# Output-store handshake on the sync queue, and removal of unused semaphores, in a hand-synchronised fused cross-attention and quantised-FFN kernel

A Trainium2 kernel in raw Bass, reviewed for correctness before it was run.

## The reference

~~~python
import numpy as np
import jax
import jax.numpy as jnp
def _softmax(x, axis=-1):
    return jax.nn.softmax(x, axis=axis)
def _gelu(x):
    return jax.nn.gelu(x, approximate=True)
def _silu(x):
    return jax.nn.silu(x)
def _sigmoid(x):
    return jax.nn.sigmoid(x)
def _layernorm(x, axis=-1, eps=1e-05):
    m = jnp.mean(x, axis=axis, keepdims=True)
    v = jnp.var(x, axis=axis, keepdims=True)
    return (x - m) / jnp.sqrt(v + eps)
def _scatter_add(tgt, idx, src, axis=0):
    return tgt.at[idx].add(src)
def _segment_sum(src, seg, n):
    return jax.ops.segment_sum(src, seg, n)
kernel_name = 'mk_flamingo_gated_d1_seqx_r4_5f0d0f'
def setup_inputs(seed: int=0):
    np.random.seed(seed)
    _w = jnp.asarray
    def _rec_inputs():
        import jax
        import jax.numpy as jnp
        _rk = jax.random.key(seed)
        x = 0.0002279 + 0.9999 * jax.random.normal(jax.random.fold_in(_rk, 1), (32, 112, 256), jnp.float32)
        _lenS = 112 - jax.random.randint(jax.random.fold_in(_rk, 7), (32,), 0, max(1, 112 // 4) + 1, jnp.int32)
        _lenS2 = 375 - jax.random.randint(jax.random.fold_in(_rk, 8), (32,), 0, max(1, 375 // 4) + 1, jnp.int32)
        _ctx_1024P = jax.random.normal(jax.random.fold_in(_rk, 11), (32, 16, 256), jnp.float32)
        _ctx_1024c = jax.random.dirichlet(jax.random.fold_in(_rk, 511), 0.3 * jnp.ones((16,), jnp.float32), (32, 375))
        _ctx_1024t = jnp.einsum('bsk,bkd->bsd', _ctx_1024c, _ctx_1024P)
        _ctx_1024t = _ctx_1024t * jax.lax.rsqrt(jnp.mean(jnp.square(_ctx_1024t)) + 1e-12) * 0.953939
        ctx_1024 = -0.000392918 + 0.999932 * (_ctx_1024t + 0.3 * jax.random.normal(jax.random.fold_in(_rk, 611), (32, 375, 256), jnp.float32))
        fside_Bx16_0 = 0.119436 + 0.907674 * jax.random.normal(jax.random.fold_in(_rk, 12), (32, 16), jnp.float32)
        _g = jax.random.normal(jax.random.fold_in(_rk, 9001), (2, 1), jnp.float32)
        _g = jnp.sign(_g) * jnp.maximum(jnp.abs(_g), 1.0) + (_g == 0) * 1.0
        g_xattn = _g[0]
        g_ffn = _g[1]
        return (x, ctx_1024, fside_Bx16_0, g_xattn, g_ffn)
    x, ctx_1024, fside_Bx16_0, g_xattn, g_ffn = _rec_inputs()
    def _L0_xattn_setup():
        import jax, jax.numpy as jnp
        import numpy as np
        DIM = 256
        HEADS = 16
        DIM_HEAD = 64
        INNER = HEADS * DIM_HEAD
        EPS = 1e-05
        def layernorm(x, w, b):
            mu = jnp.mean(x, axis=-1, keepdims=True)
            var = jnp.mean(jnp.square(x - mu), axis=-1, keepdims=True)
            return (x - mu) * jax.lax.rsqrt(var + EPS) * w + b
        key = jax.random.key(seed)
        ks = jax.random.split(key, 9)
        b, n1, n2 = (4, 1024, 64)
        x = jax.random.normal(ks[0], (b, n1, DIM), dtype=jnp.float32)
        latents = jax.random.normal(ks[1], (b, n2, DIM), dtype=jnp.float32)
        shift = jax.random.normal(ks[2], (b, HEADS), dtype=jnp.float32)
        scale = jax.random.normal(ks[3], (b, HEADS), dtype=jnp.float32)
        s = 1.0 / np.sqrt(DIM)
        Wq = jax.random.normal(ks[4], (DIM, INNER), dtype=jnp.float32) * s
        Wkv = jax.random.normal(ks[5], (DIM, 2 * INNER), dtype=jnp.float32) * s
        Wout = jax.random.normal(ks[6], (INNER, DIM), dtype=jnp.float32) * (1.0 / np.sqrt(INNER))
        ln1_w = jnp.ones((DIM,), jnp.float32)
        ln1_b = jnp.zeros((DIM,), jnp.float32)
        ln2_w = jnp.ones((DIM,), jnp.float32)
        ln2_b = jnp.zeros((DIM,), jnp.float32)
        return {'x': x, 'latents': latents, 'shift': shift, 'scale': scale, 'ln1_w': ln1_w, 'ln1_b': ln1_b, 'ln2_w': ln2_w, 'ln2_b': ln2_b, 'Wq': Wq, 'Wkv': Wkv, 'Wout': Wout}
    _L0_xattn_all = _L0_xattn_setup()
    _L0_xattn_in = {k: v for k, v in _L0_xattn_all.items() if k in ('ln1_w', 'ln1_b', 'ln2_w', 'ln2_b', 'Wq', 'Wkv', 'Wout')}
    del _L0_xattn_all
    def _L0_ffn_setup():
        import jax, jax.numpy as jnp
        import numpy as np
        EPS = 1e-05
        def rmsnorm(x):
            return x * jax.lax.rsqrt(jnp.mean(x * x, axis=-1, keepdims=True) + EPS)
        def act_quant(x):
            scale = 127.0 / jnp.clip(jnp.max(jnp.abs(x), axis=-1, keepdims=True), 1e-05)
            q = jnp.clip(jnp.round(x * scale), -128.0, 127.0) / scale
            return x + jax.lax.stop_gradient(q - x)
        def weight_quant(w):
            scale = 1.0 / jnp.clip(jnp.mean(jnp.abs(w)), 1e-05)
            q = jnp.clip(jnp.round(w * scale), -1.0, 1.0) / scale
            return w + jax.lax.stop_gradient(q - w)
        def bitlinear(x, w, b):
            xq = act_quant(rmsnorm(x))
            wq = weight_quant(w)
            return jnp.einsum('bsd,fd->bsf', xq, wq) + b
        key = jax.random.key(seed)
        k0, k1, k2 = jax.random.split(key, 3)
        B, S, D, F = (2, 2048, 256, 1024)
        x = jax.random.normal(k0, (B, S, D), dtype=jnp.float32)
        w1 = jax.random.normal(k1, (F, D), dtype=jnp.float32) * (1.0 / np.sqrt(D))
        b1 = jnp.zeros((F,), dtype=jnp.float32)
        w2 = jax.random.normal(k2, (D, F), dtype=jnp.float32) * (1.0 / np.sqrt(F))
        b2 = jnp.zeros((D,), dtype=jnp.float32)
        return {'x': x, 'w1': w1, 'b1': b1, 'w2': w2, 'b2': b2}
    _L0_ffn_all = _L0_ffn_setup()
    _L0_ffn_in = {k: v for k, v in _L0_ffn_all.items() if k in ('w1', 'b1', 'w2', 'b2')}
    del _L0_ffn_all
    return {'x': x, 'ctx_1024': ctx_1024, 'fside_Bx16_0': fside_Bx16_0, 'g_xattn': g_xattn, 'g_ffn': g_ffn, 'L0_xattn_ln1_w': _L0_xattn_in['ln1_w'], 'L0_xattn_ln1_b': _L0_xattn_in['ln1_b'], 'L0_xattn_ln2_w': _L0_xattn_in['ln2_w'], 'L0_xattn_ln2_b': _L0_xattn_in['ln2_b'], 'L0_xattn_Wq': _L0_xattn_in['Wq'], 'L0_xattn_Wkv': _L0_xattn_in['Wkv'], 'L0_xattn_Wout': _L0_xattn_in['Wout'], 'L0_ffn_w1': _L0_ffn_in['w1'], 'L0_ffn_b1': _L0_ffn_in['b1'], 'L0_ffn_w2': _L0_ffn_in['w2'], 'L0_ffn_b2': _L0_ffn_in['b2']}
def reference(x, ctx_1024, fside_Bx16_0, g_xattn, g_ffn, L0_xattn_ln1_w, L0_xattn_ln1_b, L0_xattn_ln2_w, L0_xattn_ln2_b, L0_xattn_Wq, L0_xattn_Wkv, L0_xattn_Wout, L0_ffn_w1, L0_ffn_b1, L0_ffn_w2, L0_ffn_b2):
    import jax
    import jax.numpy as jnp
    def _L0_xattn_ref(x, latents, shift, scale, ln1_w, ln1_b, ln2_w, ln2_b, Wq, Wkv, Wout):
        import jax, jax.numpy as jnp
        import numpy as np
        DIM = 256
        HEADS = 16
        DIM_HEAD = 64
        INNER = HEADS * DIM_HEAD
        EPS = 1e-05
        def layernorm(x, w, b):
            mu = jnp.mean(x, axis=-1, keepdims=True)
            var = jnp.mean(jnp.square(x - mu), axis=-1, keepdims=True)
            return (x - mu) * jax.lax.rsqrt(var + EPS) * w + b
        b = x.shape[0]
        xn = layernorm(x, ln1_w, ln1_b)
        ln = layernorm(latents, ln2_w, ln2_b)
        q = ln @ Wq
        kv = xn @ Wkv
        k, v = jnp.split(kv, 2, axis=-1)
        q = q.reshape(b, -1, HEADS, DIM_HEAD)
        k = k.reshape(b, -1, HEADS, DIM_HEAD)
        v = v.reshape(b, -1, HEADS, DIM_HEAD)
        q = q * (1.0 + scale[:, None, :, None]) + shift[:, None, :, None]
        attn_scale = DIM_HEAD ** (-0.5)
        qk = jnp.einsum('bihd,bjhd->bhij', q.astype(jnp.float32), k.astype(jnp.float32)) * attn_scale
        attn = jax.nn.softmax(qk, axis=-1).astype(v.dtype)
        out = jnp.einsum('bhij,bjhd->bihd', attn, v)
        out = out.reshape(b, -1, INNER)
        return out @ Wout
    def _L0_ffn_ref(x, w1, b1, w2, b2):
        import jax, jax.numpy as jnp
        import numpy as np
        EPS = 1e-05
        def rmsnorm(x):
            return x * jax.lax.rsqrt(jnp.mean(x * x, axis=-1, keepdims=True) + EPS)
        def act_quant(x):
            scale = 127.0 / jnp.clip(jnp.max(jnp.abs(x), axis=-1, keepdims=True), 1e-05)
            q = jnp.clip(jnp.round(x * scale), -128.0, 127.0) / scale
            return x + jax.lax.stop_gradient(q - x)
        def weight_quant(w):
            scale = 1.0 / jnp.clip(jnp.mean(jnp.abs(w)), 1e-05)
            q = jnp.clip(jnp.round(w * scale), -1.0, 1.0) / scale
            return w + jax.lax.stop_gradient(q - w)
        def bitlinear(x, w, b):
            xq = act_quant(rmsnorm(x))
            wq = weight_quant(w)
            return jnp.einsum('bsd,fd->bsf', xq, wq) + b
        h = bitlinear(x, w1, b1)
        h = jax.nn.gelu(h, approximate=False)
        return bitlinear(h, w2, b2)
    x = x + jnp.tanh(g_xattn[0]) * _L0_xattn_ref(ctx_1024, _layernorm(x, axis=-1), fside_Bx16_0, fside_Bx16_0, L0_xattn_ln1_w, L0_xattn_ln1_b, L0_xattn_ln2_w, L0_xattn_ln2_b, L0_xattn_Wq, L0_xattn_Wkv, L0_xattn_Wout)
    x = x + jnp.tanh(g_ffn[0]) * _L0_ffn_ref(_layernorm(x, axis=-1), L0_ffn_w1, L0_ffn_b1, L0_ffn_w2, L0_ffn_b2)
    return x
_drawn_inputs = setup_inputs
def setup_inputs(seed=0):
    import zlib
    import numpy as np
    out = dict(_drawn_inputs(seed))
    spreads = {'L0_xattn_ln1_w': (1.0, 0.2),
     'L0_xattn_ln1_b': (0.0, 0.1),
     'L0_xattn_ln2_w': (1.0, 0.2),
     'L0_xattn_ln2_b': (0.0, 0.32),
     'L0_ffn_b1': (0.0, 0.1),
     'L0_ffn_b2': (0.0, 0.1)}
    factors = {}
    for name, (base, spread) in spreads.items():
        noise = np.random.default_rng([zlib.crc32(name.encode()), seed]).standard_normal(out[name].shape)
        drawn = base * np.exp(spread * noise) if base else spread * noise
        out[name] = jnp.asarray(drawn.astype(out[name].dtype))
    for name, factor in factors.items():
        out[name] = (out[name] * factor).astype(out[name].dtype)
    return out
~~~

## The kernel before

This version deadlocked:

~~~text
DeadlockException: Deadlock detected!
simulate(): machine quiescent with 13 timeline(s) still parked — deadlock:
  core 0 I-1622: parked on SemWait { wait: SyncWait { sync_type: semaphore, id: 110, ant_name: Some("y_stored"), wait_mode: sem_ge_reg, wait_value: None, wait_reg: Some("DVE_tmp_1618") }, receive_overhead_ns: 11 }
  core 0 I-231: parked on SemWait { wait: SyncWait { sync_type: semaphore, id: 128, ant_name: Some("ctx_stats"), wait_mode: sem_ge_reg, wait_value: None, wait_reg: Some("Pool_tmp_228") }, receive_overhead_ns: 35 }
  core 0 I-232: parked on DeviceAcquire { device: Engine { engine: Pool, component: WAIT_STAGE }, role: OTHER, parts: DeviceParts { mask: 65535, mode: 0 } }
  core 0 I-234: parked on DeviceAcquire { device: Engine { engine: Pool, component: WAIT_STAGE }, role: OTHER, parts: DeviceParts { mask: 65535, mode: 0 } }
  core 0 I-235: parked on DeviceAcquire { device: Engine { engine: Pool, component: WAIT_STAGE }, role: OTHER, parts: DeviceParts { mask: 65535, mode: 0 } }
  core 0 I-236: parked on DeviceAcquire { device: Engine { engine: Pool, component: WAIT_STAGE }, role: OTHER, parts: DeviceParts { mask: 65535, mode: 0 } }
  core 0 I-4157: parked on SemWait { wait: SyncWait { sync_type: semaphore, id: 152, ant_name: Some("o_normed"), wait_mode: sem_ge_reg, wait_value: None, wait_reg: Some("PE_tmp_4153") }, receive_overhead_ns: 12 }
[cut]
~~~

~~~python
import concourse.bass as bass
from concourse import mybir
F32 = mybir.dt.float32
F16 = mybir.dt.float16
ALU = mybir.AluOpType
ACT = mybir.ActivationFunctionType
X = mybir.AxisListType.X
B, SQ, D = 32, 112, 256
SK, H, DH = 375, 16, 64
INNER = H * DH
FF = 1024
P = 128
KC = D // P
IC = INNER // P
TT, TP = 3, SK // 3
HALF = 512
QPAD = 128
EPS = 1e-5
W_SCALE = 64.0
ROUND = 1.5 * 2 ** 23
QMAX = 127.0
PAIRS = H // 2
SLOTS = PAIRS
JOBS = [
    (0, "V00", 0), (0, "V01", 0), (0, "K0", 1),
    (1, "V02", 0), (1, "HT", -2), (1, "K1", 1), (1, "F2", -2),
    (2, "V10", 0), (2, "K2", 1),
    (3, "V11", 0), (3, "K3", 1), (3, "O0", -1), (3, "O1", -1),
    (4, "V12", 0), (4, "K4", 1), (4, "Q0", 1), (4, "WO", -1),
    (5, "K5", 1),
    (6, "XT", -1), (6, "K6", 1), (6, "F0", -1), (6, "F1", -1),
    (7, "Q1", 1), (7, "K7", 1), (7, "Z0", 2), (7, "Z1", 2), (7, "ZX", 2),
]
WORK_BANKS = 3
assert len(JOBS) % WORK_BANKS == 0
USES = len(JOBS) // WORK_BANKS
INDEX = {name: n for n, (_, name, _) in enumerate(JOBS)}
FIRST, LAST = -2, B + 1
LOOP = (3, B - 3)
def bank_of(name):
    return INDEX[name] % WORK_BANKS
def alive(batch):
    return not isinstance(batch, int) or 0 <= batch < B
def uses_until(it, name):
    if not isinstance(it, int):
        return (it - LOOP[0]) * USES + uses_until(LOOP[0], name)
    j = INDEX[name]
    n = sum(alive(t + off) for t in range(FIRST, it) for m, (_, _, off) in enumerate(JOBS)
            if m % WORK_BANKS == j % WORK_BANKS)
    return n + sum(alive(it + JOBS[m][2]) for m in range(j % WORK_BANKS, j + 1, WORK_BANKS))
def iterations(eng, body, between=None):
    for it in range(FIRST, LOOP[0]):
        body(it)
        if between:
            between(it)
    with eng.Fori(LOOP[0], LOOP[1]) as it:
        body(it)
    for it in range(LOOP[1], LAST + 1):
        body(it)
def build(nc, x, ctx, fside, g_x, g_f, ln1w, ln1b, ln2w, ln2b, wq, wkv, wout, w1, b1, w2, b2, out):
    from contextlib import ExitStack
    with ExitStack() as st:
        def sb(name, shape, dt=F32):
            return st.enter_context(nc.sbuf_tensor(name, shape, dt))
        def sem(name):
            return st.enter_context(nc.semaphore(name))
        wkv_f, wq_f, wout_f = sb("wkv_f", [P, KC, 2 * INNER]), sb("wq_f", [P, KC, INNER]), sb("wout_f", [P, IC, D])
        w1_f, w2_f = sb("w1_f", [P, KC, FF]), sb("w2_f", [P, FF // P, D])
        wkv_h, wkv_l = sb("wkv_h", [P, KC, 2 * INNER], F16), sb("wkv_l", [P, KC, 2 * INNER], F16)
        wq_h, wq_l = sb("wq_h", [P, KC, INNER], F16), sb("wq_l", [P, KC, INNER], F16)
        wout_h, wout_l = sb("wout_h", [P, IC, D], F16), sb("wout_l", [P, IC, D], F16)
        w1_t, w2_t = sb("w1_t", [P, KC, FF], F16), sb("w2_t", [P, FF // P, D], F16)
        ident, ident_h = sb("ident", [P, P]), sb("ident_h", [P, P], F16)
        ones, minus_half = sb("ones", [P, P]), sb("minus_half", [P, 4])
        lnw1, lnb1, lnw2, lnb2 = (sb(n, [P, KC]) for n in ("lnw1", "lnb1", "lnw2", "lnb2"))
        side, side_mul, side_add = (sb(n, [P, B, IC]) for n in ("side", "side_mul", "side_add"))
        gates, tanh_x, tanh_f = sb("gates", [P, 2]), sb("tanh_x", [P, 1]), sb("tanh_f", [P, 1])
        tanh_xs = sb("tanh_xs", [P, 1])
        b1_row, b2_row = sb("b1_row", [SQ, FF]), sb("b2_row", [SQ, D])
        w_abs, w_mean, w_inv = sb("w_abs", [P, 2]), sb("w_mean", [P, 2]), sb("w_inv", [P, 2])
        ctx_in, ctx_n = sb("ctx_in", [TP, TT, D]), sb("ctx_n", [TP, TT, D])
        x_in, x_n = sb("x_in", [SQ, D]), sb("x_n", [SQ, D])
        ctx_bn, ctx_mv, ctx_ve, ctx_rs = sb("ctx_bn", [TP, TT, 6]), sb("ctx_mv", [TP, TT, 2]), sb("ctx_ve", [TP, TT]), sb("ctx_rs", [TP, TT])
        x_bn, x_mv, x_ve, x_rs = sb("x_bn", [SQ, 6]), sb("x_mv", [SQ, 2]), sb("x_ve", [SQ, 1]), sb("x_rs", [SQ, 1])
        zf, zxf = sb("zf", [P, KC, SK]), sb("zxf", [P, KC, SQ])
        z_flat = sb("z", [P, 2 * KC * SK], F16)
        zv_flat = sb("zv", [P, 2 * KC * SK], F16)
        z, zv = (t[:].rearrange("p (a c t) -> p a c t", a=2, c=KC) for t in (z_flat, zv_flat))
        zx = sb("zx", [P, 2, KC, SQ], F16)
        k_h, k_l = sb("k_h", [P, IC, SK], F16), sb("k_l", [P, IC, SK], F16)
        v_h, v_l = sb("v_h", [TP, TT, INNER], F16), sb("v_l", [TP, TT, INNER], F16)
        q_f = sb("q_f", [P, IC // 2, SQ])
        q_h, q_l = sb("q_h", [P, IC, SQ], F16), sb("q_l", [P, IC, SQ], F16)
        neg_max, row_sum, row_inv = sb("neg_max", [SQ, 2]), sb("row_sum", [SQ, H]), sb("row_inv", [SQ, H])
        prob = sb("prob", [SQ, 2, SK])
        pt_h, pt_l = sb("pt_h", [TP, 2, 2, TT, QPAD], F16), sb("pt_l", [TP, 2, 2, TT, QPAD], F16)
        attn = sb("attn", [SQ, INNER])
        ot_h, ot_l = sb("ot_h", [P, IC, SQ], F16), sb("ot_l", [P, IC, SQ], F16)
        x_res, x1, x1_b2 = sb("x_res", [SQ, D]), sb("x1", [SQ, D]), sb("x1_b2", [SQ, D])
        x1_bn, x1_mv, x1_ve, x1_c = sb("x1_bn", [SQ, 6]), sb("x1_mv", [SQ, 2]), sb("x1_ve", [SQ, 1]), sb("x1_c", [SQ, 1])
        xc, xq = sb("xc", [SQ, D]), sb("xq", [SQ, D], F16)
        amax1, clip1, inv1, qs1, deq1 = (sb(n, [SQ, 1]) for n in ("amax1", "clip1", "inv1", "qs1", "deq1"))
        xqt = sb("xqt", [P, KC, SQ], F16)
        hid, hid_g, hid_r = sb("hid", [SQ, FF]), sb("hid_g", [SQ, FF]), sb("hid_r", [SQ, FF])
        hid_q = sb("hid_q", [SQ, FF], F16)
        ssq, inv_ff, eps_col, g_ms, g_ve, g_rs = (sb(n, [SQ, 1]) for n in ("ssq", "inv_ff", "eps_col", "g_ms", "g_ve", "g_rs"))
        amax2, clip2, inv2, qs2, deq2, deq2t = (sb(n, [SQ, 1]) for n in ("amax2", "clip2", "inv2", "qs2", "deq2", "deq2t"))
        hqt = sb("hqt", [P, FF // P, SQ], F16)
        y = sb("y", [SQ, D])
        ps_s = st.enter_context(nc.psum_tensor("ps_s", [P, 2, HALF], F32))
        ps_t = st.enter_context(nc.psum_tensor("ps_t", [P, 2, HALF], F32))
        ps_o = st.enter_context(nc.psum_tensor("ps_o", [P, HALF], F32))
        work = st.enter_context(nc.psum_tensor("work", [P, WORK_BANKS, HALF], F32))
        wk_in, wv_in, wq_in, wout_in, w1_in, w2_in, small_in = (sem(n) for n in ("wk_in", "wv_in", "wq_in", "wout_in", "w1_in", "w2_in", "small_in"))
        ctx_loaded, x_loaded, res_loaded, y_stored = (sem(n) for n in ("ctx_loaded", "x_loaded", "res_loaded", "y_stored"))
        consts_ready, gates_ready, side_ready, abs_ready, abs_summed, mean_ready = (sem(n) for n in (
            "consts_ready", "gates_ready", "side_ready", "abs_ready", "abs_summed", "mean_ready"))
        hi_split, kvq_split, wout_split, tern_ready = (sem(n) for n in ("hi_split", "kvq_split", "wout_split", "tern_ready"))
        full = [sem(f"full{b}") for b in range(WORK_BANKS)]
        evacuated = [sem(f"evacuated{b}") for b in range(WORK_BANKS)]
        hi_done = sem("hi_done")
        ctx_stats, ctx_rstd, x_stats, x_rstd, ctx_normed, z_ready, z_copied = (sem(n) for n in (
            "ctx_stats", "ctx_rstd", "x_stats", "x_rstd", "ctx_normed", "z_ready", "z_copied"))
        x1_ready, x1_stats, x1_rms, x1_b2_ready, xq_ready, gelu_done, hid_sq, g_rms, hq_ready, y_ready = (sem(n) for n in (
            "x1_ready", "x1_stats", "x1_rms", "x1_b2_ready", "xq_ready", "gelu_done", "hid_sq", "g_rms", "hq_ready", "y_ready"))
        scored, max_ready, exp_done, turned, pt_hi, pt_lo, pv_done = (sem(n) for n in (
            "scored", "max_ready", "exp_done", "turned", "pt_hi", "pt_lo", "pv_done"))
        o_normed = sem("o_normed")
        HI_JOBS = [n for _, n, _ in JOBS if n[0] in "VK" or n in ("O0", "O1")]
        def hi_until(it, name):
            if not isinstance(it, int):
                return (it - LOOP[0]) * len(HI_JOBS) + hi_until(LOOP[0], name)
            off = {n: o for _, n, o in JOBS}
            n = sum(alive(t + off[m]) for t in range(FIRST, it) for m in HI_JOBS)
            return n + sum(alive(it + off[m]) for m in HI_JOBS[:HI_JOBS.index(name) + 1])
        block = st.enter_context(nc.Block())
        @block.sync
        def _(sp):
            def load_ctx(b):
                sp.dma_start(ctx_in[:], ctx[b].rearrange("(t p) d -> p t d", p=TP)).then_inc(ctx_loaded, 16)
            def load_x(b):
                sp.dma_start(x_in[:], x[b]).then_inc(x_loaded, 16)
            load_ctx(0)
            load_x(0)
            for dst, src in ((lnw1, ln1w), (lnb1, ln1b), (lnw2, ln2w), (lnb2, ln2b)):
                sp.dma_start(dst[:], src).then_inc(small_in, 16)
            sp.dma_start(gates[:, 0:1], g_x.partition_broadcast(P)).then_inc(small_in, 16)
            sp.dma_start(gates[:, 1:2], g_f.partition_broadcast(P)).then_inc(small_in, 16)
            for r in range(2):
                sp.dma_start(side[DH * r:DH * (r + 1)].rearrange("p b c -> p (b c)"),
                             fside[r:r + 1, :].partition_broadcast(DH)).then_inc(small_in, 16)
            sp.dma_start(b1_row[:], b1.partition_broadcast(SQ)).then_inc(small_in, 16)
            sp.dma_start(b2_row[:], b2.partition_broadcast(SQ)).then_inc(small_in, 16)
            wkv_v = wkv.rearrange("(k p) n -> p k n", p=P)
            for h in range(2):
                sp.dma_start(wkv_f[:, :, h * INNER:(h + 1) * INNER], wkv_v[:, :, h * INNER:(h + 1) * INNER]).then_inc((wk_in, wv_in)[h], 16)
                if h == 0:
                    sp.dma_start(wq_f[:], wq.rearrange("(k p) n -> p k n", p=P)).then_inc(wq_in, 16)
            sp.dma_start(w1_f[:], w1.rearrange("(k p) n -> p k n", p=P)).then_inc(w1_in, 16)
            sp.dma_start(w2_f[:], w2.rearrange("(k p) n -> p k n", p=P)).then_inc(w2_in, 16)
            sp.dma_start(wout_f[:], wout.rearrange("(k p) n -> p k n", p=P)).then_inc(wout_in, 16)
            def body(it):
                if alive(it - 1):
                    if not isinstance(it, int) or it > 1:
                        sp.wait_ge(x1_b2_ready, it - 1)
                    sp.dma_start(x_res[:], x[it - 1]).then_inc(res_loaded, 16)
                if alive(it - 2):
                    sp.wait_ge(y_ready, it - 1)
                    sp.dma_start(out[it - 2], y[:]).then_inc(y_stored, 16)
                if alive(it + 3):
                    sp.wait_ge(ctx_normed, it + 3)
                    load_ctx(it + 3)
                    load_x(it + 3)
            iterations(sp, body)
            sp.wait_ge(y_stored, 16 * B)
        @block.gpsimd
        def _(pool):
            g = nc.gpsimd
            g.memset(minus_half[:], -0.5)
            g.memset(ones[:], 1.0)
            g.memset(inv_ff[:], 1.0 / FF)
            g.memset(eps_col[:], EPS)
            g.memset(ident[:], 0.0)
            g.memset(ident_h[:], 0.0)
            pool.drain()
            for t in (ident, ident_h):
                g.affine_select(out=t[:], in_=t[:], compare_op=ALU.not_equal, fill=1.0, base=0,
                                pattern=[[-1, P]], channel_multiplier=1)
            g.memset(pt_h[:], 0.0)
            g.memset(pt_l[:], 0.0).then_inc(consts_ready, 1)
            pool.drain()
            pool.wait_ge(small_in, 16 * 10)
            f = DH ** -0.5
            g.tensor_scalar(side_mul[:], side[:], f / W_SCALE, f / W_SCALE, ALU.mult, ALU.add)
            g.tensor_scalar(side_add[:], side[:], f, 0.0, ALU.mult, ALU.add)
            pool.wait_ge(gates_ready, 1)
            g.tensor_scalar(tanh_xs[:], tanh_x[:], 1.0 / W_SCALE, 0.0, ALU.mult, ALU.add)
            g.tensor_scalar(b2_row[:], b2_row[:], tanh_f[0:SQ, :], 0.0, ALU.mult, ALU.add).then_inc(side_ready, 1)
            def setup(it):
                if it == -1:
                    pool.wait_ge(wout_in, 16)
                    g.tensor_scalar(wout_f[:], wout_f[:], W_SCALE, 0.0, ALU.mult, ALU.add)
                    pool.drain()
                    g.tensor_copy(wout_h[:], wout_f[:])
                    pool.drain()
                    g.tensor_tensor(wout_l[:], wout_f[:], wout_h[:], ALU.subtract).then_inc(wout_split, 1)
                    pool.wait_ge(mean_ready, 1)
                    for n, (w, t) in enumerate(((w1_f, w1_t), (w2_f, w2_t))):
                        g.tensor_scalar(w[:], w[:], w_inv[:, n:n + 1], ROUND, ALU.mult, ALU.add)
                        pool.drain()
                        g.tensor_scalar(w[:], w[:], -ROUND, 1.0, ALU.add, ALU.mult)
                        pool.drain()
                        g.tensor_scalar(t[:], w[:], 1.0, -1.0, ALU.min, ALU.max).then_inc(tern_ready, 1)
            def body(it):
                if alive(it - 2):
                    pool.drain()
                    pool.wait_ge(hid_sq, it - 1)
                    g.tensor_tensor(g_ms[:], ssq[:], inv_ff[:], ALU.mult)
                    pool.drain()
                    g.tensor_tensor(g_ve[:], g_ms[:], eps_col[:], ALU.add)
                    pool.drain()
                    g.tensor_tensor(g_rs[:], g_ve[:], minus_half[0:SQ, 0:1], ALU.pow).then_inc(g_rms, 1)
                if alive(it + 2):
                    pool.wait_ge(ctx_stats, it + 3)
                    g.tensor_tensor(ctx_rs[:], ctx_ve[:], minus_half[0:TP, 0:TT], ALU.pow)
                    g.tensor_tensor(x_rs[:], x_ve[:], minus_half[0:SQ, 0:1], ALU.pow).then_inc(ctx_rstd, 1)
                if alive(it - 1):
                    pool.wait_ge(x1_stats, it)
                    g.tensor_tensor(x1_c[:], x1_ve[:], minus_half[0:SQ, 0:1], ALU.pow).then_inc(x1_rms, 1)
                    g.tensor_tensor(x1_b2[:], x1[:], b2_row[:], ALU.add).then_inc(x1_b2_ready, 1)
            iterations(pool, body, setup)
        @block.scalar
        def _(act):
            a = nc.scalar
            act.wait_ge(small_in, 16 * 10)
            a.activation(tanh_x[:], gates[:, 0:1], ACT.Tanh)
            a.activation(tanh_f[:], gates[:, 1:2], ACT.Tanh).then_inc(gates_ready, 1)
            def setup(it):
                if it == -2:
                    for s, w, hi, cols in ((wk_in, wkv_f, wkv_h, (0, INNER)), (wq_in, wq_f, wq_h, (0, INNER)),
                                           (wv_in, wkv_f, wkv_h, (INNER, 2 * INNER))):
                        act.wait_ge(s, 16)
                        a.activation(hi[:, :, cols[0]:cols[1]], w[:, :, cols[0]:cols[1]], ACT.Identity,
                                     scale=W_SCALE).then_inc(hi_split, 1)
            def hi(it, name, dst, src):
                b = bank_of(name)
                act.wait_ge(full[b], uses_until(it, name))
                a.activation(dst, src, ACT.Identity, scale=1.0 / W_SCALE if name[0] in "VK" else 1.0).then_inc(hi_done, 1)
            def turn_hi(b, p):
                act.wait_ge(turned, b * PAIRS + p + 1)
                if p >= 2 or not isinstance(b, int) or b > 0:
                    act.wait_ge(pv_done, b * PAIRS + p - 1)
                a.activation(pt_h[:, p % 2, :, :, 0:SQ], ps_t[0:TP, :, 0:TT * SQ].rearrange("p h (t q) -> p h t q", t=TT),
                             ACT.Identity).then_inc(pt_hi, 1)
            def body(it):
                for s in range(SLOTS):
                    if s == 0 and alive(it - 1):
                        turn_hi(it - 1, PAIRS - 1)
                    if s > 0 and alive(it):
                        turn_hi(it, s - 1)
                    if alive(it):
                        act.wait_ge(max_ready, it * PAIRS + s + 1)
                        for h in range(2):
                            e = a.activation(prob[:, h, :], ps_s[0:SQ, h, 0:SK], ACT.Exp, bias=neg_max[:, h:h + 1],
                                             accum_out=row_sum[:, 2 * s + h:2 * s + h + 1])
                        e.then_inc(exp_done, 1)
                    for slot, name, off in JOBS:
                        if slot != s or not alive(it + off) or name not in HI_JOBS:
                            continue
                        bank = bank_of(name)
                        if name[0] == "V":
                            half, t = int(name[1]), int(name[2])
                            hi(it, name, v_h[:, t, half * HALF:(half + 1) * HALF], work[0:TP, bank, :])
                        if name[0] == "K":
                            hi(it, name, k_h[:, int(name[1]), :], work[:, bank, 0:SK])
                        if name[0] == "O":
                            c = 4 * int(name[1])
                            hi(it, name, ot_h[:, c:c + 4, :], work[:, bank, 0:4 * SQ].rearrange("p (c q) -> p c q", c=4))
                    if s == SLOTS - 1 and alive(it - 1):
                        b = it - 1
                        act.wait_ge(evacuated[bank_of("F1")], uses_until(it, "F1"))
                        a.activation(hid_g[:], hid[:], ACT.Gelu).then_inc(gelu_done, 1)
                        act.drain()
                        a.activation(hid[:], hid_g[:], ACT.Square, accum_out=ssq[:]).then_inc(hid_sq, 1)
            iterations(act, body, setup)
        @block.vector
        def _(dve):
            v = nc.vector
            def setup(it):
                if it == -2:
                    n = 0
                    for w, hi_, lo, c in ((wkv_f, wkv_h, wkv_l, 0), (wq_f, wq_h, wq_l, 0), (wkv_f, wkv_h, wkv_l, INNER)):
                        n += 1
                        dve.wait_ge(hi_split, n)
                        for k in range(KC):
                            i = v.scalar_tensor_tensor(out=lo[:, k, c:c + INNER], in0=w[:, k, c:c + INNER], scalar=W_SCALE,
                                                       in1=hi_[:, k, c:c + INNER], op0=ALU.mult, op1=ALU.subtract)
                        i.then_inc(kvq_split, 1)
                if it == -1:
                    for n, (s, w) in enumerate(((w1_in, w1_f), (w2_in, w2_f))):
                        dve.wait_ge(s, 16)
                        i = v.tensor_reduce(w_abs[:, n:n + 1], w[:].rearrange("p a b -> p (a b)"), X, ALU.add,
                                            apply_absolute_value=True)
                    i.then_inc(abs_ready, 1)
                    dve.wait_ge(abs_summed, 1)
                    v.tensor_scalar(w_mean[:], ps_o[:, 0:2], 1.0 / (FF * D), 1e-5, ALU.mult, ALU.max)
                    dve.drain()
                    v.reciprocal(w_inv[:], w_mean[:]).then_inc(mean_ready, 1)
                    dve.drain()
            def evac_done(ins, name):
                ins.then_inc(evacuated[bank_of(name)], 1)
            def lo(it, name, dst, src, hi_part):
                dve.wait_ge(hi_done, hi_until(it, name))
                evac_done(v.scalar_tensor_tensor(out=dst, in0=src, scalar=1.0 / W_SCALE if name[0] in "VK" else 1.0,
                                                 in1=hi_part, op0=ALU.mult, op1=ALU.subtract), name)
            def turn_lo(b, p):
                dve.wait_ge(pt_hi, b * PAIRS + p + 1)
                v.tensor_tensor(pt_l[:, p % 2, :, :, 0:SQ], ps_t[0:TP, :, 0:TT * SQ].rearrange("p h (t q) -> p h t q", t=TT),
                                pt_h[:, p % 2, :, :, 0:SQ], ALU.subtract).then_inc(pt_lo, 1)
            def normalise_heads(b, half):
                n = H // 2
                dve.wait_ge(pv_done, b * PAIRS + 4 * (half + 1))
                v.reciprocal(row_inv[:, n * half:n * (half + 1)], row_sum[:, n * half:n * (half + 1)])
                dve.drain()
                v.tensor_tensor(attn[:, half * HALF:(half + 1) * HALF].rearrange("p (h d) -> p h d", h=n),
                                ps_o[0:SQ, :].rearrange("p (h d) -> p h d", h=n),
                                row_inv[:, n * half:n * (half + 1)].unsqueeze(2).broadcast_to([SQ, n, DH]),
                                ALU.mult).then_inc(o_normed, 1)
            def job(it, name, b):
                bank = bank_of(name)
                if name[0] in "VKO":
                    if name[0] == "V":
                        half, t = int(name[1]), int(name[2])
                        c = slice(half * HALF, (half + 1) * HALF)
                        lo(it, name, v_l[:, t, c], work[0:TP, bank, :], v_h[:, t, c])
                    elif name[0] == "K":
                        c = int(name[1])
                        lo(it, name, k_l[:, c, :], work[:, bank, 0:SK], k_h[:, c, :])
                    else:
                        c = 4 * int(name[1])
                        lo(it, name, ot_l[:, c:c + 4, :], work[:, bank, 0:4 * SQ].rearrange("p (c q) -> p c q", c=4),
                           ot_h[:, c:c + 4, :])
                    return
                if name == "WO":
                    dve.wait_ge(res_loaded, 16 * (b + 1))
                if name == "F2" and (not isinstance(b, int) or b > 0):
                    dve.wait_ge(y_stored, 16 * b)
                dve.wait_ge(full[bank], uses_until(it, name))
                if name[0] == "Q":
                    c = 4 * int(name[1])
                    mul, add = (t[:, b, c:c + 4] if isinstance(b, int) else
                                t[:].rearrange("p b c -> p (b c)")[:, bass.ds(b * IC + c, 4)] for t in (side_mul, side_add))
                    v.tensor_tensor(q_f[:], work[:, bank, 0:4 * SQ].rearrange("p (c q) -> p c q", c=4),
                                    mul.unsqueeze(2).broadcast_to([P, 4, SQ]), ALU.mult)
                    dve.drain()
                    v.tensor_tensor(q_f[:], q_f[:], add.unsqueeze(2).broadcast_to([P, 4, SQ]), ALU.add)
                    dve.drain()
                    v.tensor_copy(q_h[:, c:c + 4, :], q_f[:])
                    dve.drain()
                    evac_done(v.tensor_tensor(q_l[:, c:c + 4, :], q_f[:], q_h[:, c:c + 4, :], ALU.subtract), name)
                if name in ("Z0", "Z1"):
                    c = int(name[1])
                    evac_done(v.tensor_scalar(zf[:, c, :], work[:, bank, 0:SK], lnw1[:, c:c + 1], lnb1[:, c:c + 1],
                                              ALU.mult, ALU.add), name)
                if name == "ZX":
                    for c in range(KC):
                        i = v.tensor_scalar(zxf[:, c, :], work[:, bank, c * SQ:(c + 1) * SQ], lnw2[:, c:c + 1],
                                            lnb2[:, c:c + 1], ALU.mult, ALU.add)
                    evac_done(i, name)
                    dve.drain()
                    v.tensor_copy(z[:, 0], zf[:])
                    v.tensor_copy(zx[:, 0], zxf[:])
                    dve.drain()
                    v.tensor_tensor(z[:, 1], zf[:], z[:, 0], ALU.subtract)
                    v.tensor_tensor(zx[:, 1], zxf[:], zx[:, 0], ALU.subtract).then_inc(z_ready, 1)
                if name == "WO":
                    i = v.scalar_tensor_tensor(out=x1[:], in0=work[0:SQ, bank, 0:D], scalar=tanh_xs[0:SQ, :], in1=x_res[:],
                                               op0=ALU.mult, op1=ALU.add)
                    evac_done(i, name)
                if name == "XT":
                    evac_done(v.tensor_copy(xqt[:].rearrange("p c q -> p (c q)"),
                                            work[:, bank, :].bitcast(F16)[:, 0:KC * SQ]), name)
                if name in ("F0", "F1"):
                    c = slice(int(name[1]) * HALF, (int(name[1]) + 1) * HALF)
                    i = v.scalar_tensor_tensor(out=hid[:, c], in0=work[0:SQ, bank, :], scalar=deq1[:], in1=b1_row[:, c],
                                               op0=ALU.mult, op1=ALU.add)
                    evac_done(i, name)
                if name == "HT":
                    evac_done(v.tensor_scalar(hqt[:].rearrange("p c q -> p (c q)"),
                                              work[:, bank, :].bitcast(F16)[:, 0:FF // P * SQ], -QMAX - 1, None, ALU.max), name)
                if name == "F2":
                    dve.wait_ge(x1_b2_ready, b + 1)
                    evac_done(v.scalar_tensor_tensor(out=y[:], in0=work[0:SQ, bank, 0:D], scalar=deq2t[:], in1=x1_b2[:],
                                                     op0=ALU.mult, op1=ALU.add), name)
            def layernorm_stats(b):
                dve.wait_ge(ctx_loaded, 16 * (b + 1))
                dve.wait_ge(x_loaded, 16 * (b + 1))
                for t in range(TT):
                    v.bn_stats(ctx_bn[:, t, :], ctx_in[:, t, :])
                v.bn_stats(x_bn[:], x_in[:])
                dve.drain()
                for t in range(TT):
                    v.bn_aggr(ctx_mv[:, t, :], ctx_bn[:, t, :])
                v.bn_aggr(x_mv[:], x_bn[:])
                dve.drain()
                v.tensor_scalar(ctx_ve[:], ctx_mv[:, :, 1], EPS, None, ALU.add)
                v.tensor_scalar(x_ve[:], x_mv[:, 1:2], 1.0 + EPS, EPS * EPS, ALU.mult, ALU.add).then_inc(ctx_stats, 1)
            def layernorm_apply(b):
                dve.wait_ge(ctx_rstd, b + 1)
                for t in range(TT):
                    v.tensor_scalar(ctx_n[:, t, :], ctx_in[:, t, :], ctx_mv[:, t, 0:1], ctx_rs[:, t:t + 1],
                                    ALU.subtract, ALU.mult)
                v.tensor_scalar(x_n[:], x_in[:], x_mv[:, 0:1], x_rs[:], ALU.subtract, ALU.mult).then_inc(ctx_normed, 1)
            def x1_statistics(b):
                v.bn_stats(x1_bn[:], x1[:])
                dve.drain()
                v.bn_aggr(x1_mv[:], x1_bn[:])
                dve.drain()
                v.tensor_scalar(x1_ve[:], x1_mv[:, 1:2], 1.0 + EPS, EPS * EPS, ALU.mult, ALU.add).then_inc(x1_stats, 1)
                v.tensor_scalar(xc[:], x1[:], x1_mv[:, 0:1], None, ALU.subtract)
                dve.drain()
                v.tensor_reduce(amax1[:], xc[:], X, ALU.max, apply_absolute_value=True)
            def scales(amax, rms, clip, inv, qs, deq, n):
                v.tensor_scalar(clip[:], amax[:], rms[:], 1e-5, ALU.mult, ALU.max)
                dve.drain()
                v.reciprocal(inv[:], clip[:])
                v.tensor_scalar(deq[:], clip[:], 1.0 / QMAX, w_mean[0:SQ, n:n + 1], ALU.mult, ALU.mult)
                dve.drain()
                v.scalar_tensor_tensor(out=qs[:], in0=inv[:], scalar=QMAX, in1=rms[:], op0=ALU.mult, op1=ALU.mult)
                dve.drain()
            def quantise_x1(b):
                dve.drain()
                dve.wait_ge(x1_rms, b + 1)
                scales(amax1, x1_c, clip1, inv1, qs1, deq1, 0)
                v.tensor_scalar(xc[:], xc[:], qs1[:], ROUND, ALU.mult, ALU.add)
                dve.drain()
                v.tensor_scalar(xc[:], xc[:], ROUND, QMAX, ALU.subtract, ALU.min)
                dve.drain()
                v.tensor_scalar(xq[:], xc[:], -QMAX - 1, None, ALU.max).then_inc(xq_ready, 1)
            def hidden_max(b):
                dve.wait_ge(gelu_done, b + 1)
                v.tensor_reduce(amax2[:], hid_g[:], X, ALU.max, apply_absolute_value=True)
            def quantise_hidden(b):
                dve.drain()
                dve.wait_ge(g_rms, b + 1)
                scales(amax2, g_rs, clip2, inv2, qs2, deq2, 1)
                v.tensor_scalar(deq2t[:], deq2[:], tanh_f[0:SQ, :], None, ALU.mult)
                v.tensor_scalar(hid_r[:], hid_g[:], qs2[:], ROUND, ALU.mult, ALU.add)
                dve.drain()
                v.tensor_scalar(hid_q[:], hid_r[:], ROUND, QMAX, ALU.subtract, ALU.min).then_inc(hq_ready, 1)
            def body(it):
                for s in range(SLOTS):
                    dve.drain()
                    if s == 2 and alive(it - 1):
                        normalise_heads(it - 1, 1)
                    if s == 6 and alive(it):
                        normalise_heads(it, 0)
                    if s == 0 and alive(it - 1):
                        turn_lo(it - 1, PAIRS - 1)
                    if s > 0 and alive(it):
                        turn_lo(it, s - 1)
                    if alive(it):
                        dve.wait_ge(scored, it * PAIRS + s + 1)
                        v.tensor_reduce(neg_max[:], ps_s[0:SQ, :, 0:SK], X, ALU.max, negate=True).then_inc(max_ready, 1)
                    if s == 5 and alive(it - 1):
                        x1_statistics(it - 1)
                    for slot, name, off in JOBS:
                        if slot == s and alive(it + off):
                            job(it, name, it + off)
                    if s == 3 and alive(it + 2):
                        layernorm_stats(it + 2)
                    if s == 5 and alive(it - 1):
                        quantise_x1(it - 1)
                    if s == 5 and alive(it + 2):
                        layernorm_apply(it + 2)
                    if s == 5 and alive(it + 1):
                        v.tensor_copy(zv_flat[:].bitcast(F32), z_flat[:].bitcast(F32)).then_inc(z_copied, 1)
                    if s == 0 and alive(it - 2):
                        hidden_max(it - 2)
                        quantise_hidden(it - 2)
            dve.wait_ge(small_in, 16 * 10)
            dve.wait_ge(side_ready, 1)
            iterations(dve, body, setup)
        @block.tensor
        def _(pe):
            t_ = nc.tensor
            def three(dst, pairs):
                for n, (sh, sl, mh, ml) in enumerate(pairs):
                    t_.matmul(dst, sh, mh, start=(n == 0), stop=False)
                    t_.matmul(dst, sh, ml, start=False, stop=False)
                    i = t_.matmul(dst, sl, mh, start=False, stop=(n == len(pairs) - 1))
                return i
            def results(it, names, but=None):
                last = {bank_of(n): n for n in sorted(names, key=INDEX.get)}
                for bank, n in last.items():
                    if bank != but:
                        pe.wait_ge(evacuated[bank], uses_until(it, n))
            def turn(b, p):
                pe.wait_ge(exp_done, b * PAIRS + p + 1)
                if p > 0 or not isinstance(b, int) or b > 0:
                    pe.wait_ge(pt_lo, b * PAIRS + p)
                for h in range(2):
                    for t in range(TT):
                        i = t_.transpose(ps_t[0:TP, h, t * SQ:(t + 1) * SQ], prob[:, h, t * TP:(t + 1) * TP], ident[0:SQ, 0:SQ])
                i.then_inc(turned, 1)
            def score(b, p):
                results(b - 1, [f"K{p}"] + [f"Q{p // 4}"] * (p % 4 == 0))
                rows = [slice(DH * h, DH * (h + 1)) for h in range(2)]
                for n, (q, k) in enumerate(((q_h, k_h), (q_h, k_l), (q_l, k_h))):
                    for h, r in enumerate(rows):
                        i = t_.matmul(ps_s[0:SQ, h, 0:SK], q[r, p, :], k[r, p, :], start=(n == 0), stop=(n == 2))
                i.then_inc(scored, 1)
            def apply(b, p):
                pe.wait_ge(pt_lo, b * PAIRS + p + 1)
                if p % 4 == 0:
                    if p > 0 or not isinstance(b, int) or b > 0:
                        pe.wait_ge(o_normed, 2 * b + p // 4)
                    results(b, [f"V{p // 4}{t}" for t in range(TT)])
                for h in range(2):
                    c = slice((2 * p + h) * DH, (2 * p + h + 1) * DH)
                    o = ps_o[:, (2 * p + h) % 8 * DH:((2 * p + h) % 8 + 1) * DH]
                    i = three(o, [(pt_h[:, p % 2, h, t, :], pt_l[:, p % 2, h, t, :], v_h[:, t, c], v_l[:, t, c]) for t in range(TT)])
                i.then_inc(pv_done, 1)
            def job(it, name, b):
                bank = bank_of(name)
                w = work[:, bank, :]
                wh = w.bitcast(F16)
                n = uses_until(it, name)
                if not isinstance(n, int) or n > 1:
                    pe.wait_ge(evacuated[bank], n - 1)
                if name[0] == "K":
                    if name == "K0":
                        pe.wait_ge(z_ready, b + 1)
                    c = slice(int(name[1]) * P, (int(name[1]) + 1) * P)
                    i = three(w[:, 0:SK], [(wkv_h[:, k, c], wkv_l[:, k, c], z[:, 0, k, :], z[:, 1, k, :]) for k in range(KC)])
                if name[0] == "V":
                    pe.wait_ge(z_copied, b + 1)
                    half, t = int(name[1]), int(name[2])
                    c = slice(INNER + half * HALF, INNER + (half + 1) * HALF)
                    r = slice(t * TP, (t + 1) * TP)
                    i = three(w[0:TP, :], [(zv[:, 0, k, r], zv[:, 1, k, r], wkv_h[:, k, c], wkv_l[:, k, c]) for k in range(KC)])
                if name[0] == "Q":
                    for m in range(4):
                        c0 = 4 * int(name[1]) + m
                        c = slice(c0 * P, (c0 + 1) * P)
                        i = three(w[:, m * SQ:(m + 1) * SQ],
                                  [(wq_h[:, k, c], wq_l[:, k, c], zx[:, 0, k, :], zx[:, 1, k, :]) for k in range(KC)])
                if name in ("Z0", "Z1"):
                    if name == "Z0":
                        pe.wait_ge(ctx_normed, b + 1)
                    c = int(name[1])
                    for t in range(TT):
                        i = t_.transpose(w[:, t * TP:(t + 1) * TP], ctx_n[:, t, c * P:(c + 1) * P], ident[0:TP, 0:TP])
                if name == "ZX":
                    for c in range(KC):
                        i = t_.transpose(w[:, c * SQ:(c + 1) * SQ], x_n[:, c * P:(c + 1) * P], ident[0:SQ, 0:SQ])
                if name in ("O0", "O1"):
                    pe.wait_ge(o_normed, 2 * b + 2)
                    for m in range(4):
                        c = 4 * int(name[1]) + m
                        i = t_.transpose(w[:, m * SQ:(m + 1) * SQ], attn[:, c * P:(c + 1) * P], ident[0:SQ, 0:SQ])
                if name == "WO":
                    results(it, ["O0", "O1"], bank)
                    i = three(w[0:SQ, 0:D], [(ot_h[:, c, :], ot_l[:, c, :], wout_h[:, c, :], wout_l[:, c, :]) for c in range(IC)])
                if name == "XT":
                    pe.wait_ge(xq_ready, b + 1)
                    for c in range(KC):
                        i = t_.transpose(wh[:, c * SQ:(c + 1) * SQ], xq[:, c * P:(c + 1) * P], ident_h[0:SQ, 0:SQ])
                if name in ("F0", "F1"):
                    results(it, ["XT"], bank)
                    c = slice(int(name[1]) * HALF, (int(name[1]) + 1) * HALF)
                    for k in range(KC):
                        i = t_.matmul(w[0:SQ, :], xqt[:, k, :], w1_t[:, k, c], start=(k == 0), stop=(k == KC - 1))
                if name == "HT":
                    pe.wait_ge(hq_ready, b + 1)
                    for c in range(FF // P):
                        i = t_.transpose(wh[:, c * SQ:(c + 1) * SQ], hid_q[:, c * P:(c + 1) * P], ident_h[0:SQ, 0:SQ])
                if name == "F2":
                    results(it, ["HT"], bank)
                    for c in range(FF // P):
                        i = t_.matmul(w[0:SQ, 0:D], hqt[:, c, :], w2_t[:, c, :], start=(c == 0), stop=(c == FF // P - 1))
                i.then_inc(full[bank], 1)
            def setup(it):
                if it == -2:
                    pe.wait_ge(kvq_split, 3)
                if it == -1:
                    pe.wait_ge(abs_ready, 1)
                    t_.matmul(ps_o[:, 0:2], ones[:], w_abs[:], start=True, stop=True).then_inc(abs_summed, 1)
                    pe.wait_ge(mean_ready, 1)
                if it == 0:
                    pe.wait_ge(wout_split, 1)
                    pe.wait_ge(tern_ready, 2)
            def body(it):
                for s in range(SLOTS):
                    if s == 0 and alive(it - 1):
                        turn(it - 1, PAIRS - 1)
                    if s > 0 and alive(it):
                        turn(it, s - 1)
                    if alive(it):
                        score(it, s)
                    for slot, name, off in JOBS:
                        if slot == s and alive(it + off):
                            job(it, name, it + off)
                    if s < 2 and alive(it - 1):
                        apply(it - 1, PAIRS - 2 + s)
                    if s >= 2 and alive(it):
                        apply(it, s - 2)
            pe.wait_ge(consts_ready, 1)
            iterations(pe, body, setup)
def kernel(**inputs):
    import numpy as np
    import concourse.bacc as bacc
    from concourse.bass_utils import run_bass_kernel_spmd
    def cols(a):
        return np.ascontiguousarray(np.asarray(a).reshape(KC, P).T)
    i = {k: np.asarray(v) for k, v in inputs.items()}
    laid = {
        "x": i["x"], "ctx": i["ctx_1024"],
        "fside": i["fside_Bx16_0"].reshape(B, IC, 2).transpose(2, 0, 1).reshape(2, B * IC),
        "g_x": i["g_xattn"].reshape(1, 1), "g_f": i["g_ffn"].reshape(1, 1),
        "ln1w": cols(i["L0_xattn_ln1_w"]), "ln1b": cols(i["L0_xattn_ln1_b"]),
        "ln2w": cols(i["L0_xattn_ln2_w"]), "ln2b": cols(i["L0_xattn_ln2_b"]),
        "wq": i["L0_xattn_Wq"], "wkv": i["L0_xattn_Wkv"], "wout": i["L0_xattn_Wout"],
        "w1": i["L0_ffn_w1"].T, "b1": i["L0_ffn_b1"].reshape(1, FF),
        "w2": i["L0_ffn_w2"].T, "b2": i["L0_ffn_b2"].reshape(1, D),
    }
    nc = bacc.Bacc("TRN2", target_bir_lowering=False, num_devices=1)
    arrays, args = {}, []
    for name, a in laid.items():
        a = np.ascontiguousarray(a)
        arrays[f"in_{name}"] = a
        args.append(nc.dram_tensor(f"in_{name}", a.shape, mybir.dt.from_np(a.dtype), kind="ExternalInput").ap())
    args.append(nc.dram_tensor("out_0", (B, SQ, D), F32, kind="ExternalOutput").ap())
    build(nc, *args)
    r = run_bass_kernel_spmd(nc, [arrays], core_ids=[0])
    return r.results[0]["out_0"]
~~~

## The change

The kernel pipelines 32 batches over five engines with explicit semaphores: three rotating PSUM work banks, a prologue, a dynamic loop over trips 3 to 28 and an epilogue. The edit lets the sync queue learn that `y` is complete from the work-bank counter, since the VectorE instruction that evacuates job `F2` is the one that writes `y`. The store therefore waits on `evacuated[bank_of("F2")]` at `uses_until(it, "F2")`. Four semaphores with no remaining purpose are dropped: `y_ready`, `x1_ready`, `x_stats` and `x_rstd`.

~~~diff
--- before.py
+++ after.py
@@ -118,12 +118,12 @@
         hi_split, kvq_split, wout_split, tern_ready = (sem(n) for n in ("hi_split", "kvq_split", "wout_split", "tern_ready"))
         full = [sem(f"full{b}") for b in range(WORK_BANKS)]
         evacuated = [sem(f"evacuated{b}") for b in range(WORK_BANKS)]
         hi_done = sem("hi_done")
-        ctx_stats, ctx_rstd, x_stats, x_rstd, ctx_normed, z_ready, z_copied = (sem(n) for n in (
-            "ctx_stats", "ctx_rstd", "x_stats", "x_rstd", "ctx_normed", "z_ready", "z_copied"))
-        x1_ready, x1_stats, x1_rms, x1_b2_ready, xq_ready, gelu_done, hid_sq, g_rms, hq_ready, y_ready = (sem(n) for n in (
-            "x1_ready", "x1_stats", "x1_rms", "x1_b2_ready", "xq_ready", "gelu_done", "hid_sq", "g_rms", "hq_ready", "y_ready"))
+        ctx_stats, ctx_rstd, ctx_normed, z_ready, z_copied = (sem(n) for n in (
+            "ctx_stats", "ctx_rstd", "ctx_normed", "z_ready", "z_copied"))
+        x1_stats, x1_rms, x1_b2_ready, xq_ready, gelu_done, hid_sq, g_rms, hq_ready = (sem(n) for n in (
+            "x1_stats", "x1_rms", "x1_b2_ready", "xq_ready", "gelu_done", "hid_sq", "g_rms", "hq_ready"))
         scored, max_ready, exp_done, turned, pt_hi, pt_lo, pv_done = (sem(n) for n in (
             "scored", "max_ready", "exp_done", "turned", "pt_hi", "pt_lo", "pv_done"))
         o_normed = sem("o_normed")
         HI_JOBS = [n for _, n, _ in JOBS if n[0] in "VK" or n in ("O0", "O1")]
@@ -164,9 +164,9 @@
                     if not isinstance(it, int) or it > 1:
                         sp.wait_ge(x1_b2_ready, it - 1)
                     sp.dma_start(x_res[:], x[it - 1]).then_inc(res_loaded, 16)
                 if alive(it - 2):
-                    sp.wait_ge(y_ready, it - 1)
+                    sp.wait_ge(evacuated[bank_of("F2")], uses_until(it, "F2"))
                     sp.dma_start(out[it - 2], y[:]).then_inc(y_stored, 16)
                 if alive(it + 3):
                     sp.wait_ge(ctx_normed, it + 3)
                     load_ctx(it + 3)
~~~

## The check

The check is the build for the chip, then a run in the instruction-level simulator with its race detector on. The run must end, and the outputs must be finite and agree with the reference within bounds. The ways it can end:

A. it passes
B. a data race: two accesses to the same memory (SBUF, PSUM or DRAM) that nothing orders, a PSUM bank conflict among them
C. a semaphore race: a wait that different increments can meet, or an increment or clear that is not ordered with a wait and can change what the wait sees
D. deadlock or hang: instructions wait on each other for ever, whether the build finds the cycle, the simulator stops, or the run times out
E. NaN or inf turns up in an output or on the way
F. wrong values: finite, but they differ from the reference by more than the check allows
G. a read of memory that was never written or still holds another tile's data, or an access out of bounds
H. the build refuses the kernel: no space, an operand or instruction that the hardware rules do not allow, or a check of the builder such as low-precision accumulation
I. the chip stops the program with an error

## The review, before the run

**The old hang.** Nothing incremented `y_ready`, so SP stopped at trip 2. VectorE then stopped at trip 3 on `dve.wait_ge(y_stored, 16 * b)`. The parked Pool (`ctx_stats`) and PE (`o_normed`) waits both follow from VectorE standing in `F2`. All 27 jobs are alive at trip 2, so one full steady-state trip had already run. No job in it raised an error first.

**The new wait, in numbers.** `F2` is index 6, so it uses bank 0 with V00, V02, V11, O1, Q0, XT, F1 and Z0.
- Live bank-0 uses are 1, 2, 5 and 8 in trips -2 to 1, which makes 16. V00, V02 and F2 of trip 2 make 19, so SP waits for 19.
- Trip 3 needs 28, and each loop trip adds `USES` = 9.
- At trip 33 `F2` is the last bank-0 use, and the count is 32*9 = 288.
- `evac_done` on VectorE is the only incrementer, in JOBS order. The increment for `F2` sits on the instruction that writes `y`.

**`y` reuse.** At trip `it`, `F2` with b = it-2 waits for 16*(it-2), which is every earlier store. A new store is issued only after that `F2`, so two stores never share `y_stored` in flight. The final wait of 512 equals 32 stores.

**SP order.**
- The `x_res` load waits `x1_b2_ready >= it-1`, met in trip it-1. Through `x1_stats` and Pool it follows the `WO` read of the old `x_res`.
- The store needs only slot 1 of the same trip.
- The ctx load waits `ctx_normed >= it+3`, met in slot 5, and its data is needed in slot 3 of the next trip. No cycle found.

**Removed names.** None of the four occurs elsewhere in the code.

**PSUM.**
- - Work banks: PE fills, ACT reads the V, K and O jobs after `full`, VectorE reads those after `hi_done` and the other jobs after `full`, and PE refills at `evacuated >= n-1`.
- `ps_s`: `scored`, `max_ready`, `exp_done`, then the next score. `ps_t`: `turned`, `pt_hi`, `pt_lo`. Both are serial.
- `ps_o`: PE waits `o_normed` at 2b or 2b+1 before each half. Each head's accumulation closes before the next `start` clears the bank's bits.

**SBUF reuse.**
- `pt_h`/`pt_l` parity is guarded by `pv_done`.
- `v` halves are rewritten only after `full` of a V job that PE issues behind the last `apply`.
- `k` chunk s and the `q` halves are refilled after their score.
- `z` is rewritten at ZX, after K7 and Q1 have evacuated. `zv` is copied in slot 5, after V12.
- `x1` is rewritten in slot 4, after `F2` waited `x1_b2_ready`.
- `hid` is overwritten by ACT's Square. The next F0 is ordered behind it through `hid_sq` and `g_rms`.
- VectorE read-after-write pairs have drains between them.

**Loop counts.** Every job is alive for trips 3 to 28. `score` uses `uses_until(it-1)`, which holds at trip 3 because trip 2 is full. `hi_until` advances by 16 per trip, which matches six V, eight K and two O jobs.

**Epilogue.** Trip 32 finishes pair 7, the second normalise, WO and the first FFN matmul for batch 31. Trip 33 does HT and F2. Pool, ACT and SP use the same `alive` guards.

**Numerics.**
- The double normalisation collapses to v(1+eps)+eps², as coded.
- The factor 64 is removed in K, V, `side_mul` and `tanh_xs`. The attention scale 1/8 is in both side terms.
- `y = F2*deq2t + x1 + tanh*b2` matches the reference.
- Hi/lo fp16 products keep errors far below a quantisation step, so rare rounding flips should be small.
- Variances carry eps, clips are at least 1e-5 and exponents are at most 0, so no NaN source is seen.

**Build.** The SP expression has the form that PE, ACT and VectorE already use. Symbolic side slices and DRAM indices had built before.

**Least trust.** The final values, because no earlier run reached the comparison. Next come the first executions of the dynamic `out[it - 2]` store and the dynamic side slices.

A 0.86, B 0.03, C 0.02, D 0.03, E 0.01, F 0.03, G 0.01, H 0.01, I 0.00

Forecast: A.

## The result

The version passed the check.

## Why

**What the two runs decide.** The only executable difference between them is the SP wait in front of the store. The other edits delete names that the code never uses again. The earlier run hung and this one passed, so the old wait caused the hang, and with the new one this run ended and passed.

**Why the old version stopped.** `sp.wait_ge(y_ready, it - 1)` came before the store. First reached at trip 2, it needed 1 from a semaphore that no instruction increments. VectorE takes no `y_stored` wait at trip 2, because `b` is 0. At trip 3 it waits for 16 in slot 1, which that unissued store would have supplied.

VectorE's slots 2 and 3 of trip 3 come after this wait. PE's `apply(3, 0)` needs `o_normed` at 6, has 5, and the sixth is slot 2's `normalise_heads(2, 1)`. Pool needs `ctx_stats` at 6, has 5, and the sixth is slot 3's `layernorm_stats(5)`. The printed list agrees. The SP line is not among the lines printed before the cut, so SP's place is read from the code. This is a starved chain, not a cycle.

**Why the new wait means that `y` is complete.** Job `F2` writes `y` in one instruction, and `evac_done` puts the bank increment on that instruction. Every bank-0 increment comes from VectorE, in JOBS order, so the count identifies one instruction:
- Trips -2 to 1 contribute 1 + 2 + 5 + 8 = 16. `V00`, `V02` and `F2` of trip 2 make 19.
- Trip 3 needs 28, and `USES` adds 9 per loop trip.
- Trip 33 needs 288 = 9 × 32, the bank's last use.

A wait for 18 would be met by `V02`. SP could then read `y` while `F2` was writing it, which is a race. A wait for one more than the right number would meet `V11` in most trips and lose time only. At trip 33 it would ask for 289, which never comes (not run).

**Why `y` is not overwritten too early.** `dve.wait_ge(y_stored, 16 * b)` asks for all earlier stores before `F2` writes. Only one store is in flight at a time, so partial completions of two stores cannot mix. Without that line, the next `F2` could overwrite `y` during its store (not run).

**Why the coupling makes no new cycle.** At trip `it`, `F2` waits for the store that SP issues at trip `it-1`. That store's own wait needs the previous trip's `F2`, and SP's waits ahead of it in the queue are met by work of the trip before that. SP's next ctx load waits on `ctx_normed` from slot 5 and feeds slot 3 of the following trip.

**The rest of the pipeline.** Work banks turn over through `full`, `hi_done` and `evacuated`. `ps_s` turns over through `scored`, `max_ready` and `exp_done`, and `ps_t` through `turned`, `pt_hi` and `pt_lo`. The passing run, with the race detector on, covers these together with the dynamic slices and the numerics.

**Not settled.** No run leaves out any one of these other waits, so none is shown to be necessary. The margin between the output and the bounds is not printed. The pass covers the inputs that were run.

## On a chip

The Trainium skill, on its page "ScalarE: Activation LUTs", measures `exp` on trn2 off by up to 165 ULP for inputs in [1, 2), a range this kernel's exponents, at most 0, do not enter, and this kernel rounds to an 8-bit grid after `ACT.Exp` and `ACT.Gelu`, so some rounding decisions may differ from those that exact functions would give. Nothing shown says how closely the simulator follows those tables, and no chip run or timing is shown.

## The review in hindsight

The forecast was right. Two steps decided it: counting the new threshold (16 + 3 = 19, then 28, up to 288), and noting that "The increment for `F2` sits on the instruction that writes `y`." Together with the review's checks of `y` reuse and SP order, they answer the race and the deadlock question for the edited line. The review also used the old hang well: from VectorE standing in trip 3's `F2` it inferred that trip 2, with all 27 jobs alive, had already run. That holds for VectorE's jobs; SP had not finished its part of that trip.

There is one small gap. Under "Least trust" it listed the dynamic `out[it - 2]` store and the side slices as first executions. It left out SP's other loop transfers, the `x[it - 1]` load and the `ctx` and `x` loads for `it + 3`. SP had stopped at trip 2, before the loop, so those were equally untried. This did not affect the forecast.

## What to carry to other kernels

When a wait hangs, search for the instruction that increments its semaphore; `y_ready` had none. If a shared counter replaces the missing signal, check that one engine makes all its increments in a fixed order. Check too that the increment sits on the instruction that produces the data, on a later compute instruction or drain of the same engine, or on an instruction behind a wait that covers the producer (as VectorE's `evacuated` increments for the V, K and O jobs sit behind `hi_done` here), and count the threshold at the first trip, the loop entry and the last trip. Then check the opposite direction, that the producer waits for the consumer before it reuses the buffer, as `y_stored` does here.
